# A change to a kernel

A Trainium2 kernel in Tile for eight cores. Each change is traced through the code before it is run; then its result is given, and at the end why.

## The reference

~~~python
import numpy as np
import jax
import jax.numpy as jnp
def _softmax(x, axis=-1):
    return jax.nn.softmax(x, axis=axis)
def _gelu(x):
    return jax.nn.gelu(x, approximate=True)
def _silu(x):
    return jax.nn.silu(x)
def _sigmoid(x):
    return jax.nn.sigmoid(x)
def _layernorm(x, axis=-1, eps=1e-05):
    m = jnp.mean(x, axis=axis, keepdims=True)
    v = jnp.var(x, axis=axis, keepdims=True)
    return (x - m) / jnp.sqrt(v + eps)
def _scatter_add(tgt, idx, src, axis=0):
    return tgt.at[idx].add(src)
def _segment_sum(src, seg, n):
    return jax.ops.segment_sum(src, seg, n)
kernel_name = 'mk_adj_resnorm_d2_adj_r2_c3e8ef'
def setup_float32(seed: int=0):
    np.random.seed(seed)
    _w = jnp.asarray
    def _rec_inputs():
        import jax
        import jax.numpy as jnp
        _gk = jax.random.key(0)
        x = -0.000929 + 1 * jax.random.normal(jax.random.fold_in(_gk, 1), (8192, 128), jnp.float32)
        _a = jax.random.bernoulli(jax.random.fold_in(_gk, 2), 0.000244141, (8192, 8192))
        _a = jnp.logical_or(_a, jnp.swapaxes(_a, -1, -2))
        _a = jnp.logical_or(_a, jnp.eye(8192, dtype=bool))
        _af = _a.astype(jnp.float32)
        _af = _af * jax.random.uniform(jax.random.fold_in(_gk, 3), (8192, 8192), jnp.float32, 0.05, 1)
        adj = _af
        return (x, adj)
    x, adj = _rec_inputs()
    def _L0_gnn_setup():
        import jax, jax.numpy as jnp
        import numpy as np
        OVERFLOW_MARGIN = 1e-08
        N, D, OUT = (4096, 128, 128)
        key = jax.random.key(0)
        k1, k2, k3 = jax.random.split(key, 3)
        values = jax.random.normal(k1, (N, D), dtype=jnp.float32)
        adjacency = jax.random.uniform(k2, (N, N), dtype=jnp.float32)
        W = jax.random.normal(k3, (D, OUT), dtype=jnp.float32) * 0.05
        b = jnp.zeros((OUT,), dtype=jnp.float32)
        return {'values': values, 'adjacency': adjacency, 'W': W, 'b': b}
    _L0_gnn_all = _L0_gnn_setup()
    _L0_gnn_in = {k: v for k, v in _L0_gnn_all.items() if k in ('W', 'b')}
    del _L0_gnn_all
    def _L1_gnn_setup():
        import jax, jax.numpy as jnp
        import numpy as np
        N = 8192
        C = 128
        F = 128
        key = jax.random.key(0)
        k1, k2, k3, k4 = jax.random.split(key, 4)
        X = jax.random.normal(k1, (N, C), dtype=jnp.float32)
        adj = jax.random.uniform(k2, (N, N), dtype=jnp.float32)
        W = jax.random.normal(k3, (C, F), dtype=jnp.float32) * 0.05
        b = jax.random.normal(k4, (F,), dtype=jnp.float32) * 0.05
        return {'X': X, 'adj': adj, 'W': W, 'b': b}
    _L1_gnn_all = _L1_gnn_setup()
    _L1_gnn_in = {k: v for k, v in _L1_gnn_all.items() if k in ('W', 'b')}
    del _L1_gnn_all
    return {'x': x, 'adj': adj, 'L0_gnn_W': _L0_gnn_in['W'], 'L0_gnn_b': _L0_gnn_in['b'], 'L1_gnn_W': _L1_gnn_in['W'], 'L1_gnn_b': _L1_gnn_in['b']}
def reference_float32(x, adj, L0_gnn_W, L0_gnn_b, L1_gnn_W, L1_gnn_b):
    import jax
    import jax.numpy as jnp
    def _L0_gnn_ref(values, adjacency, W, b):
        import jax, jax.numpy as jnp
        import numpy as np
        OVERFLOW_MARGIN = 1e-08
        N, D, OUT = (4096, 128, 128)
        fc_sc = values @ W + b
        d = jnp.sum(adjacency, axis=1)
        d_inv_sqrt = 1.0 / (jnp.sqrt(d) + OVERFLOW_MARGIN)
        laplacian = adjacency * d_inv_sqrt[:, None] * d_inv_sqrt[None, :]
        return laplacian @ fc_sc
    def _L1_gnn_ref(X, adj, W, b):
        import jax, jax.numpy as jnp
        import numpy as np
        N = 8192
        C = 128
        F = 128
        adj_hat = adj + jnp.eye(adj.shape[0], dtype=adj.dtype)
        d_inv_sqrt = 1.0 / jnp.sqrt(jnp.sum(adj_hat, axis=1))
        adj_norm = adj_hat * d_inv_sqrt[:, None] * d_inv_sqrt[None, :]
        out = adj_norm @ (X @ W) + b
        return jax.nn.relu(out)
    x = _layernorm(x + _L0_gnn_ref(x, adj, L0_gnn_W, L0_gnn_b), axis=-1)
    x = _layernorm(x + _L1_gnn_ref(x, adj, L1_gnn_W, L1_gnn_b), axis=-1)
    return x
_drawn_inputs = setup_float32
def setup_float32(seed=0):
    import zlib
    import numpy as np
    out = dict(_drawn_inputs(seed))
    spreads = {'L0_gnn_b': (0.0, 0.1)}
    factors = {}
    for name, (base, spread) in spreads.items():
        noise = np.random.default_rng([zlib.crc32(name.encode()), seed]).standard_normal(out[name].shape)
        drawn = base * np.exp(spread * noise) if base else spread * noise
        out[name] = jnp.asarray(drawn.astype(out[name].dtype))
    for name, factor in factors.items():
        out[name] = (out[name] * factor).astype(out[name].dtype)
    return out
def setup_inputs():
    return {k: jnp.asarray(v).astype(jnp.bfloat16) for k, v in setup_float32(0).items()}
def reference(**inputs):
    out = reference_float32(**{k: v.astype(jnp.float32) for k, v in inputs.items()})
    return jax.tree.map(lambda v: v.astype(jnp.bfloat16), out)
~~~

## The kernel

This version passes the check below.

~~~python
from concourse import mybir
from concourse.masks import make_identity
BF = mybir.dt.bfloat16
F32 = mybir.dt.float32
ACT = mybir.ActivationFunctionType
ALU = mybir.AluOpType
NT = 8
def input_shard_spec():
    return {
        "x": (("core_a", "core_b", "hbm"), None),
        "adj": (("core_a", "core_b", "hbm"), None),
    }
def kernel(tc, ins, outs):
    nc = tc.nc
    x, adj = ins["x"], ins["adj"]
    out = outs[0]
    P = 128
    with (
        tc.sbuf_pool(name="big", bufs=1) as big,
        tc.sbuf_pool(name="work", bufs=3) as work,
        tc.psum_pool(name="acc", bufs=1) as accp,
        tc.psum_pool(name="tp", bufs=2) as tpp,
        tc.psum_pool(name="mm", bufs=2) as mmp,
    ):
        AT = [big.tile([P, 8, 4, P, 2], BF, name=f"AT{t}") for t in range(NT)]
        H0x = [big.tile([P, 2, 8, P], BF, name=f"H0_{k}") for k in range(4)]
        H0 = [H0x[t // 2][:, t % 2] for t in range(NT)]
        OUTM = [big.tile([P, 2, P], BF, name=f"H0m_{k}") for k in range(4)]
        H0m = [OUTM[t // 2][:, t % 2] for t in range(NT)]
        H1x = [big.tile([P, 4, 8, P], BF, name=f"H1_{t}") for t in range(2)]
        H1 = [H1x[t // 4][:, t % 4] for t in range(NT)]
        H1m = [big.tile([P, P], BF, name=f"H1m_{t}") for t in range(NT)]
        OUTR = [h.rearrange("p t c f -> p (t c f)").rearrange("p (c t f) -> p c t f", c=8, t=2) for h in H0x]
        junkA, junkV = (big.tile([P, 2048], BF, name=f"junk{k}") for k in range(2))
        nat_bufs = [big.tile([P, 4096], BF, name=f"nat{k}")[:] for k in range(2)]
        nat_bufs += [h.rearrange("p a c f -> p (a c f)") for h in H1x]
        xs = big.tile([P, NT, P], BF, name="xs")
        fc = big.tile([P, NT, P], F32, name="fc")
        x1f = fc
        w0 = big.tile([P, P], BF, name="w0")
        w1 = big.tile([P, P], BF, name="w1")
        b0 = big.tile([P, P], BF, name="b0")
        b1 = big.tile([P, P], BF, name="b1")
        w1c = big.tile([P, P], BF, name="w1c")
        center = big.tile([P, P], BF, name="center")
        ident = big.tile([P, P], BF, name="ident")
        ident32 = big.tile([P, P], F32, name="ident32")
        fold = big.tile([P, 32], F32, name="fold")
        eps = big.tile([P, 1], F32, name="eps")
        dpart = [big.tile([P, 5], F32, name=f"dp_{t}") for t in range(NT)]
        s0 = big.tile([P, NT], F32, name="s0")
        s1 = big.tile([P, NT], F32, name="s1")
        mv0 = big.tile([P, NT, 2], F32, name="mv0")
        sd0 = big.tile([P, NT], F32, name="sd0")
        rs0 = big.tile([P, NT], F32, name="rs0")
        q0 = big.tile([P, NT], F32, name="q0")
        sq0 = big.tile([P, NT], F32, name="sq0")
        sq1 = big.tile([P, NT], F32, name="sq1")
        acc = [accp.tile([P, 4, P], F32, name=f"acc{k}") for k in range(4)]
        z = lambda i: acc[i % 4][:, i // 4, :]
        with (
            tc.collective(
                replica_groups=[list(range(8))],
                shared_outs=[h[:] for h in H0x + H1x],
                sems=2 * NT + 5,
            ) as cc,
            tc.manual_schedule(),
        ):
            sems = list(cc.sems)
            def bcast_rows(dst, src, sem):
                inc = cc.remote_dma_broadcast_einops(
                    dst, src, remote_sem=sem, repeat="R (a y) f -> S (R y) a f", sizes={"a": 8, "y": 16}
                )
                cc.wait_inc(sem, inc, acquire=[dst])
            def bcast_out(dst, src, sem):
                inc = cc.remote_dma_broadcast_einops(dst, src, remote_sem=sem, repeat="R p f -> S p R f")
                cc.wait_inc(sem, inc, acquire=[dst])
            flat = lambda tile: tile.rearrange("p c t f -> p c (t f)")
            nat = {}
            nat_n = [0]
            def load(t, half, part, gate=None):
                if part == 0:
                    nat_n[0] += 1
                n = nat_bufs[(nat_n[0] - 1) % 4].rearrange("p (j k) -> p j k", j=2)
                v = adj.rearrange("(h j x t) (q k) -> t h q x j k", t=8, h=2, j=2, q=4)[t, half]
                if t < NT - 1:
                    pieces = [(slice(0, 2), q) for q in (2 * part, 2 * part + 1)]
                else:
                    pieces = [(slice(part, part + 1), q) for q in range(4)]
                for j, q in pieces:
                    dma = nc.sync.dma_start(out=n[32 * q : 32 * q + 32, j], in_=v[q][:, j])
                    if gate is not None:
                        tc.add_manual_dep(
                            dma.ins,
                            gate.ins.name,
                            mybir.DependencyInfo(mybir.DependencyClass.Sync, mybir.DependencyReason.DATA),
                            reason="keep the DMA queues short for the exchange",
                        )
                        gate = None
                if part == 1:
                    for j in range(2):
                        nat[t, 2 * half + j] = n[:, j]
            chunks = [(t, half, part) for t in range(NT) for half in range(2) for part in range(2)]
            def load_next(n, gate=None):
                for _ in range(n):
                    if chunks:
                        load(*chunks.pop(0), gate=gate)
                        gate = None
            def transpose(t, gr):
                src = nat[t, gr].bitcast(F32).rearrange("p (s a y b) -> p a b s y", s=2, a=8, b=4)
                dst = AT[t].rearrange("p a b m r -> p (a b m r)").bitcast(F32)
                dst = dst.rearrange("p (a b m) -> p a b m", a=8, b=4)[:, :, :, 32 * gr : 32 * gr + 32]
                nc.vector.transpose(dst, src)
            def dsum(eng, t, gr, lo=0, hi=2048, col=None):
                col = gr if col is None else col
                src = nat[t, gr][:, lo:hi]
                acc_ = dpart[t][:, col : col + 1]
                if eng == "act":
                    nc.scalar.activation(out=junkA[:, lo:hi], in_=src, func=ACT.Copy, accum_out=acc_)
                else:
                    nc.vector.tensor_scalar(
                        out=junkV[:, lo:hi], in0=src, scalar1=1.0, scalar2=0.0, op0=ALU.mult, op1=ALU.add, accum_out=acc_
                    )
            def consume(t):
                dsum("act", t, 0)
                dsum("act", t, 1)
                transpose(t, 0)
                if t < NT - 1:
                    transpose(t, 1)
                if t == 0:
                    constants()
                    first_linear(0)
                    first_linear(1)
                if t < NT - 1:
                    dsum("act", t, 2)
                    dsum("dve", t, 3)
                else:
                    dsum("dve", t, 2)
                    dsum("act", t, 3, 0, 512, 3)
                    dsum("dve", t, 3, 512, 2048, 4)
                    transpose(t, 1)
                transpose(t, 2)
                transpose(t, 3)
                if t == 0:
                    first_bias(0)
                    first_bias(1)
                if t == 1:
                    center_w1()
            dps = {}
            def deg_mm(t):
                ps = mmp.tile([P, 512], F32, name="mm")
                dps[t] = ps[:, :1]
                cols = [0, 1, 3, 2] if t < NT - 1 else [0, 1, 2, 4, 3]
                for n, j in enumerate(cols):
                    gr = min(j, 3)
                    nc.tensor.matmul(
                        ps[32 * gr : 32 * gr + 32, :1],
                        lhsT=fold[:],
                        rhs=dpart[t][:, j : j + 1],
                        start=n < 3 or j == 4 or t < NT - 1,
                        stop=j != 4,
                        skip_group_check=True,
                    )
                dps[t] = ps[:, :1]
            def scales(t):
                c = slice(t, t + 1)
                nc.scalar.activation(out=sq0[:, c], in_=dps[t], func=ACT.Sqrt)
                nc.vector.tensor_scalar(out=sq0[:, c], in0=sq0[:, c], scalar1=1e-8, scalar2=None, op0=ALU.add)
                nc.scalar.activation(out=sq1[:, c], in_=dps[t], func=ACT.Sqrt, bias=1.0)
                nc.vector.reciprocal(s0[:, c], sq0[:, c])
                h = nc.vector.tensor_scalar(out=H0m[t], in0=fc[:, t, :], scalar1=s0[:, c], scalar2=None, op0=ALU.mult)
                bcast_rows(H0[t], H0m[t], sems[t])
                return h
            def inverses(t):
                c = slice(t, t + 1)
                nc.vector.reciprocal(s1[:, c], sq1[:, c])
            def lhsT(i, a, t):
                return AT[i][:, a, t // 2, :, t % 2]
            begun = set()
            left = {i: 64 for i in range(NT)}
            def mmA(i, t):
                for a in range(8):
                    left[i] -= 1
                    nc.tensor.matmul(
                        z(i),
                        lhsT=lhsT(i, a, t),
                        rhs=H0[t][:, a, :],
                        start=i % 4 not in begun,
                        stop=left[i] == 0,
                        skip_group_check=True,
                    )
                    begun.add(i % 4)
            begunB = set()
            leftB = {i: 65 for i in range(NT)}
            def mmB1(i, l, rh):
                leftB[i] -= 1
                nc.tensor.matmul(
                    z(i), lhsT=l, rhs=rh, start=i % 4 not in begunB, stop=leftB[i] == 0, skip_group_check=True
                )
                begunB.add(i % 4)
            nc.gpsimd.dma_start(out=xs[:], in_=x.rearrange("(p t) f -> p t f", t=NT))
            nc.gpsimd.dma_start(out=w0[:], in_=ins["L0_gnn_W"][:, :])
            nc.gpsimd.dma_start(out=b0[:], in_=ins["L0_gnn_b"][:].partition_broadcast(P))
            nc.gpsimd.dma_start(out=w1[:], in_=ins["L1_gnn_W"][:, :])
            nc.gpsimd.dma_start(out=b1[:], in_=ins["L1_gnn_b"][:].partition_broadcast(P))
            load_next(8)
            make_identity(nc, ident[:])
            def constants():
                nc.vector.memset(eps[:], 1e-5)
                nc.vector.tensor_scalar(out=center[:], in0=ident[:], scalar1=-1.0 / P, scalar2=None, op0=ALU.add)
                nc.vector.tensor_reduce(
                    out=fold[:], in_=ident.rearrange("p (g y) -> p y g", g=4), axis=mybir.AxisListType.X, op=ALU.add
                )
                nc.gpsimd.tensor_copy(ident32[:], ident[:])
            fc_ps = []
            def first_linear(h):
                tp = tpp.tile([P, 4, P], BF, name="tp")
                for j in range(4):
                    nc.tensor.transpose(tp[:, j, :], xs[:, 4 * h + j, :], ident[:])
                xT = work.tile([P, 4, P], BF, name="xT")
                nc.scalar.copy(xT[:], tp[:])
                ps = mmp.tile([P, 4, P], F32, name="mm")
                for j in range(4):
                    nc.tensor.matmul(ps[:, j, :], lhsT=xT[:, j, :], rhs=w0[:], start=True, stop=True)
                fc_ps.append(ps)
            def first_bias(h):
                for j in range(4):
                    nc.vector.tensor_tensor(out=fc[:, 4 * h + j, :], in0=fc_ps[h][:, j, :], in1=b0[:], op=ALU.add)
            def center_w1():
                ps = mmp.tile([P, P], F32, name="mm")
                nc.tensor.matmul(ps[:], lhsT=center[:], rhs=w1[:], start=True, stop=True)
                nc.scalar.copy(w1c[:], ps[:])
            def warm(n):
                ps = tpp.tile([P, 512], F32, name="tp")
                for _ in range(n):
                    nc.tensor.matmul(
                        ps[:], lhsT=ident[:], rhs=xs[:, 0:4, :].rearrange("p t f -> p (t f)"), start=True, stop=True
                    )
            for r in range(NT):
                consume(r)
                first = {4: 4, 5: 5, 6: 5, 7: 3}.get(r, 0)
                for i in range(first):
                    mmA(i, r - 1)
                if r == 3:
                    warm(4)
                deg_mm(r)
                gate = scales(r)
                load_next(4, gate if r > 1 else None)
                if r > 0:
                    inverses(r - 1)
                for i in range(first, r):
                    mmA(i, r - 1)
                if 1 <= r < 4:
                    warm(6)
                for t in range(r):
                    mmA(r, t)
            inverses(NT - 1)
            def norm(src, dst_list):
                st = work.tile([P, 6], F32, name="st")
                mv = work.tile([P, 2], F32, name="mv")
                sd = work.tile([P, 1], F32, name="sd")
                rs = work.tile([P, 1], F32, name="rs")
                nc.vector.bn_stats(st[:], src)
                nc.vector.bn_aggr(mv[:], st[:])
                nc.scalar.activation(out=sd[:], in_=mv[:, 1:2], func=ACT.Sqrt, bias=eps[:])
                nc.vector.reciprocal(rs[:], sd[:])
                for eng, dst in dst_list:
                    eng.tensor_scalar(
                        out=dst, in0=src, scalar1=mv[:, 0:1], scalar2=rs[:], op0=ALU.subtract, op1=ALU.mult
                    )
            def ep0_u(i):
                nc.vector.scalar_tensor_tensor(
                    out=x1f[:, i, :], in0=z(i), scalar=s0[:, i : i + 1], in1=xs[:, i, :], op0=ALU.mult, op1=ALU.add
                )
            st0 = {}
            def ep0_stats(i):
                st0[i] = work.tile([P, 6], F32, name="st0")
                nc.vector.bn_stats(st0[i][:], x1f[:, i, :])
            def ep0_aggr(i):
                nc.vector.bn_aggr(mv0[:, i, :], st0[i][:])
                nc.scalar.activation(out=sd0[:, i : i + 1], in_=mv0[:, i, 1:2], func=ACT.Sqrt, bias=eps[:])
            def ep0_recip(i):
                nc.vector.reciprocal(rs0[:, i : i + 1], sd0[:, i : i + 1])
            def ep0_q(i):
                c = slice(i, i + 1)
                nc.vector.tensor_tensor(out=q0[:, c], in0=rs0[:, c], in1=s1[:, c], op=ALU.mult)
            uT = {}
            def ep0_T(i):
                tp = tpp.tile([P, P], F32, name="tp")
                nc.tensor.transpose(tp[:], x1f[:, i, :], ident32[:])
                uT[i] = work.tile([P, P], BF, name="uT")
                nc.scalar.copy(uT[i][:], tp[:])
            def ep0_W(i):
                ps = mmp.tile([P, P], F32, name="mm")
                nc.tensor.matmul(ps[:], lhsT=uT[i][:], rhs=w1c[:], start=True, stop=True)
                nc.scalar.activation(out=H1m[i][:], in_=ps[:], func=ACT.Copy, scale=q0[:, i : i + 1])
                bcast_rows(H1[i], H1m[i][:], sems[NT + i])
            def ep0_x1(i):
                nc.gpsimd.tensor_scalar(
                    out=x1f[:, i, :],
                    in0=x1f[:, i, :],
                    scalar1=mv0[:, i, 0:1],
                    scalar2=rs0[:, i : i + 1],
                    op0=ALU.subtract,
                    op1=ALU.mult,
                )
            def l1_set(t, rows):
                for i in rows:
                    for a in range(8):
                        mmB1(i, lhsT(i, a, t), H1[t][:, a, :])
            STEPS = [(ep0_u, 0), (ep0_aggr, 2), (ep0_stats, 1), (ep0_T, 1), (ep0_recip, 3), (ep0_q, 4), (ep0_W, 4)]
            def step(k):
                for f, lag in STEPS:
                    if 0 <= k - lag < NT:
                        f(k - lag)
            for k in range(NT):
                mmA(k, NT - 1)
                step(k)
            late = list(range(NT, NT + 4))
            step(late.pop(0))
            for t in range(4):
                for i in range(NT):
                    l1_set(t, [i])
                    if i % 2 and late:
                        step(late.pop(0))
                    if t == 3:
                        mmB1(i, ident[:], H1m[i][:])
            for i in range(NT):
                ep0_x1(i)
            def ep1(i):
                v = work.tile([P, P], F32, name="u")
                w = work.tile([P, P], F32, name="w")
                nc.vector.scalar_tensor_tensor(
                    out=v[:], in0=z(i), scalar=s1[:, i : i + 1], in1=b1[:], op0=ALU.mult, op1=ALU.add
                )
                nc.vector.scalar_tensor_tensor(
                    out=w[:], in0=v[:], scalar=0.0, in1=x1f[:, i, :], op0=ALU.max, op1=ALU.add
                )
                norm(w[:], [(nc.vector, OUTM[i // 2][:, i % 2, :])])
            ov = out.rearrange("(c p t) f -> p c (t f)", c=8, t=NT)
            for i in range(NT):
                for t in range(4, NT):
                    for a in range(8):
                        mmB1(i, lhsT(i, a, t), H1[t][:, a, :])
                ep1(i)
                k = i // 2
                if i >= NT - 2:
                    bcast_out(OUTR[k][:, :, i % 2, :], OUTM[k][:, i % 2, :], sems[2 * NT + i - 3])
                elif i % 2 == 1:
                    bcast_out(flat(OUTR[k]), OUTM[k].rearrange("p t f -> p (t f)"), sems[2 * NT + k])
                if i % 2 == 1:
                    nc.sync.dma_start(out=ov[:, :, 256 * k : 256 * k + 256], in_=flat(OUTR[k]))
~~~

## The check

Each version is built for the chip and then run in the instruction-level simulator with its race detector on. The run must end, and the outputs must be finite and agree with the reference within bounds. A version can fail by a data race, a semaphore race, a deadlock, NaN or inf, wrong values, a read of memory that it has not written, or a refusal by the build. The simulator fills memory that was never written with NaN and refuses most reads of bytes that still belong to an earlier tile. Tile gives a tile its slot at its first write; tiles of one tag take their slots in the order in which the code first writes them, while other ready work may be reordered; a deadlock over slots is found when the kernel is built.

## Change 1, to the kernel above

~~~diff
--- before.py
+++ after.py
@@ -4,6 +4,7 @@
 F32 = mybir.dt.float32
 ACT = mybir.ActivationFunctionType
 ALU = mybir.AluOpType
+NAT_ORDER = (0, 1, 2, 3, 0, 1, 2, 3, 0, 2, 3, 1, 2, 3, 0, 1)
 NT = 8
 def input_shard_spec():
     return {
@@ -31,7 +32,9 @@
         H1 = [H1x[t // 4][:, t % 4] for t in range(NT)]
         H1m = [big.tile([P, P], BF, name=f"H1m_{t}") for t in range(NT)]
         OUTR = [h.rearrange("p t c f -> p (t c f)").rearrange("p (c t f) -> p c t f", c=8, t=2) for h in H0x]
-        junkA, junkV = (big.tile([P, 2048], BF, name=f"junk{k}") for k in range(2))
+        junkV = big.tile([P, 2048], BF, name="junkV")[:]
+        junkA32 = big.tile([P, 1024], F32, name="junkA")[:]
+        junkA = junkA32.bitcast(BF)
         nat_bufs = [big.tile([P, 4096], BF, name=f"nat{k}")[:] for k in range(2)]
         nat_bufs += [h.rearrange("p a c f -> p (a c f)") for h in H1x]
         xs = big.tile([P, NT, P], BF, name="xs")
@@ -81,7 +84,7 @@
             def load(t, half, part, gate=None):
                 if part == 0:
                     nat_n[0] += 1
-                n = nat_bufs[(nat_n[0] - 1) % 4].rearrange("p (j k) -> p j k", j=2)
+                n = nat_bufs[NAT_ORDER[nat_n[0] - 1]].rearrange("p (j k) -> p j k", j=2)
                 v = adj.rearrange("(h j x t) (q k) -> t h q x j k", t=8, h=2, j=2, q=4)[t, half]
                 if t < NT - 1:
                     pieces = [(slice(0, 2), q) for q in (2 * part, 2 * part + 1)]
@@ -111,8 +114,7 @@
                 dst = AT[t].rearrange("p a b m r -> p (a b m r)").bitcast(F32)
                 dst = dst.rearrange("p (a b m) -> p a b m", a=8, b=4)[:, :, :, 32 * gr : 32 * gr + 32]
                 nc.vector.transpose(dst, src)
-            def dsum(eng, t, gr, lo=0, hi=2048, col=None):
-                col = gr if col is None else col
+            def dsum(eng, t, gr, col, lo=0, hi=2048):
                 src = nat[t, gr][:, lo:hi]
                 acc_ = dpart[t][:, col : col + 1]
                 if eng == "act":
@@ -121,9 +123,13 @@
                     nc.vector.tensor_scalar(
                         out=junkV[:, lo:hi], in0=src, scalar1=1.0, scalar2=0.0, op0=ALU.mult, op1=ALU.add, accum_out=acc_
                     )
+            def sums(t):
+                if t < NT - 1:
+                    return [(0, 0), (1, 1), (4, 2), (3, 3), (2, 2)]
+                return [(0, 0), (1, 1), (2, 2), (4, 3), (3, 3)]
             def consume(t):
-                dsum("act", t, 0)
-                dsum("act", t, 1)
+                dsum("act", t, 0, 0)
+                dsum("act", t, 1, 1)
                 transpose(t, 0)
                 if t < NT - 1:
                     transpose(t, 1)
@@ -132,15 +138,16 @@
                     first_linear(0)
                     first_linear(1)
                 if t < NT - 1:
-                    dsum("act", t, 2)
-                    dsum("dve", t, 3)
+                    dsum("act", t, 2, 2, 0, 1536)
+                    dsum("dve", t, 2, 4, 1536, 2048)
+                    dsum("dve", t, 3, 3)
+                    transpose(t, 2)
+                    transpose(t, 3)
                 else:
-                    dsum("dve", t, 2)
-                    dsum("act", t, 3, 0, 512, 3)
-                    dsum("dve", t, 3, 512, 2048, 4)
+                    dsum("dve", t, 2, 2)
+                    dsum("act", t, 3, 3, 0, 512)
+                    dsum("dve", t, 3, 4, 512, 2048)
                     transpose(t, 1)
-                transpose(t, 2)
-                transpose(t, 3)
                 if t == 0:
                     first_bias(0)
                     first_bias(1)
@@ -149,6 +156,18 @@
             dps = {}
             def deg_mm(t):
                 ps = mmp.tile([P, 512], F32, name="mm")
+                dps[t] = ps[:, :1]
+                seen = set()
+                for col, gr in sums(t):
+                    nc.tensor.matmul(
+                        ps[32 * gr : 32 * gr + 32, :1],
+                        lhsT=fold[:],
+                        rhs=dpart[t][:, col : col + 1],
+                        start=gr not in seen,
+                        stop=True,
+                        skip_group_check=True,
+                    )
+                    seen.add(gr)
                 dps[t] = ps[:, :1]
                 cols = [0, 1, 3, 2] if t < NT - 1 else [0, 1, 2, 4, 3]
                 for n, j in enumerate(cols):
@@ -191,7 +210,7 @@
                     )
                     begun.add(i % 4)
             begunB = set()
-            leftB = {i: 65 for i in range(NT)}
+            leftB = {i: 64 for i in range(NT)}
             def mmB1(i, l, rh):
                 leftB[i] -= 1
                 nc.tensor.matmul(
@@ -252,8 +271,11 @@
                     mmA(i, r - 1)
                 if 1 <= r < 4:
                     warm(6)
-                for t in range(r):
-                    mmA(r, t)
+                if r < NT - 1:
+                    for t in range(r):
+                        mmA(r, t)
+            transpose(NT - 1, 2)
+            transpose(NT - 1, 3)
             inverses(NT - 1)
             def norm(src, dst_list):
                 st = work.tile([P, 6], F32, name="st")
@@ -314,8 +336,12 @@
                     if 0 <= k - lag < NT:
                         f(k - lag)
             for k in range(NT):
+                if k == NT - 1:
+                    for t in range(NT - 1):
+                        mmA(k, t)
                 mmA(k, NT - 1)
                 step(k)
+            own = junkA32.rearrange("p (t f) -> p t f", t=NT)
             late = list(range(NT, NT + 4))
             step(late.pop(0))
             for t in range(4):
@@ -323,15 +349,17 @@
                     l1_set(t, [i])
                     if i % 2 and late:
                         step(late.pop(0))
-                    if t == 3:
-                        mmB1(i, ident[:], H1m[i][:])
             for i in range(NT):
                 ep0_x1(i)
+                nc.gpsimd.tensor_scalar(
+                    out=own[:, i, :], in0=H1m[i][:], scalar1=s1[:, i : i + 1], scalar2=None, op0=ALU.mult
+                )
+                nc.gpsimd.tensor_tensor(out=own[:, i, :], in0=own[:, i, :], in1=b1[:], op=ALU.add)
             def ep1(i):
                 v = work.tile([P, P], F32, name="u")
                 w = work.tile([P, P], F32, name="w")
                 nc.vector.scalar_tensor_tensor(
-                    out=v[:], in0=z(i), scalar=s1[:, i : i + 1], in1=b1[:], op0=ALU.mult, op1=ALU.add
+                    out=v[:], in0=z(i), scalar=s1[:, i : i + 1], in1=own[:, i, :], op0=ALU.mult, op1=ALU.add
                 )
                 nc.vector.scalar_tensor_tensor(
                     out=w[:], in0=v[:], scalar=0.0, in1=x1f[:, i, :], op0=ALU.max, op1=ALU.add
~~~

### Trace

1. The hunks, in order.
 - `NAT_ORDER`: 16 slot numbers, used by `load` in place of `(nat_n[0] - 1) % 4`. It touches `nat0`, `nat1` and `H1x[0]`, `H1x[1]`.
 - `junkA`: now a bf16 view of F32 tile `junkA32` [128,1024].
 - `dsum`, `sums`, `consume`: `col` is an argument. For t<7, group 2 splits into column 2 (0..1536, ACT) and column 4 (1536..2048, DVE). For t=7, transposes 2 and 3 leave `consume`.
 - `deg_mm`: a new loop over `sums(t)` is put before the old `cols` loop. No old line is deleted.
 - `leftB`: 65 becomes 64.
 - Round loop: `mmA(7, t)` for t<7 moves to k=7 of the later loop; `transpose(7, 2)` and `transpose(7, 3)` come after the rounds.
 - Epilogue: the `ident` matmul goes. Two GpSimd instructions per i write `own`, a view of `junkA32`, and `ep1` reads it.

2. Does each load go to a buffer whose old contents are consumed? The load number is 2t+half. `load_next(8)` takes 8 chunks, which is t=0 and 1; then round r's `load_next(4, ...)` loads t=r+2, after `consume(r)` and before `consume(r+1)`.
 - Start: t=0 in 0,1; t=1 in 2,3.
 - r=0: t=2, numbers 4,5, slots 0,1; t=0 is consumed. Clean.
 - r=1: t=3, numbers 6,7, slots 2,3; t=1 is consumed. Clean.
 - r=2: t=4, numbers 8,9, slots 0 and 2. Slot 2 holds t=3 half 0, which `consume(3)` reads only in the next round.

3. What does that overwrite do? `nat[t, 2 * half + j] = n[:, j]` makes `nat[3,0]` and `nat[3,1]` views of slot 2. In program order the t=4 half 1 DMA comes after the t=3 load and before the reads by `dsum("act", 3, 0, 0)` and `transpose(3, 0)`. Tile tracks that order: the second DMA waits for the first, and the reads wait for the second. There is no unordered pair, but `AT[3]` groups 0 and 1 and `dpart[3]` columns 0 and 1 come from t=4's rows. This is a loss of data on every schedule.

4. The remaining trips. r=3: t=5, numbers 10,11, slots 3 and 1, while t=4 is live in 0 and 2: clean. r=4: t=6, numbers 12,13, slots 2 and 3, while t=5 half 0 is live in slot 3: overwritten too, so `nat[5,0]` and `nat[5,1]` show t=6 half 1. r=5: t=7, numbers 14,15, slots 0,1, while t=6 is in 2,3: clean.

5. Can the overwrite be a deadlock? The t=4 load's gate is the `H0m[2]` instruction of `scales(2)`, which does not depend on t=3's data. The DMA proceeds. No cycle.

6. `deg_mm` for t<7. The new loop yields quadrant 2 as `(4, 2)` with start, then `(2, 2)` without: the full sum. The old loop follows on the same `ps`: `cols = [0, 1, 3, 2]`, with `start=n < 3 or j == 4 or t < NT - 1` true for all. At j=2, `gr` is 2, so rows 64..95 are overwritten with column 2 alone. The Trainium skill's PSUM page says a first matmul clears the has-written bits of the bank and quadrants it writes and then overwrites. Column 4 is lost, so every group-2 row of t=0..6 lacks columns 1536..2048 of each quarter in its degree: a quarter of the adjacency.

7. `deg_mm` at t=7. The old `cols` is `[0, 1, 2, 4, 3]`; j=4 starts quadrant 3 and j=3 accumulates. The result is right. Matmuls start and complete in program order on TensorE, so the two loops raise no conflict among themselves.

8. How large is step 6? A row has its diagonal and about four other entries, each in 0.05..1. Losing a quarter changes many degrees strongly. Some rows have all their entries in the lost part and get degree 0. Does that make inf? `sq0` becomes 0+1e-8 and `s0` about 1e8. The first layer's row can reach about 1e16, its variance about 1e32, below the F32 limit near 3e38. `rs0` is about 1e-16 and `q0` scales the product back. `sq1` is sqrt(0+1). All remain finite.

9. Are peers' writes into `H1x` safe with t=7 transposed late? t=7 sits in slots 0 and 1, `nat0` and `nat1`, not in `H1x`. The last local reads of slots 2 and 3 are t=6's, before `scales(7)` on DVE, and t=6's ACT sums are ahead of the ACT sqrt of t=7. A peer sends `H1m` only after `mmA(0, 7)` has `H0[7]` from this core. Closed by that exchange.

10. `mmA(7, ...)` at k=7. `begun` already holds bank 3 from i=3, so z(7) starts with bits clear and accumulates; `left[7]` goes 64 to 0 in 8 times 8. `transpose(7, 2)` and `(7, 3)` are ahead in program order, so `AT[7]` is complete. `ep0_u(3)` reads the same bank at k=3; Tile serialises same-bank accesses by two engines. `l1_set(0, [0])` follows `ep0_u(7)`, so no unread z loses its value.

11. `own`. The 1024 F32 columns split as 8 by 128. Its writers run on GpSimd from SBUF operands `H1m`, `s1`, `b1`, legal there, with no PSUM. The last `junkA` write is the t=7 sum, long before and tracked on the same tile. `ep1` reads after both writes, same index i. The algebra is s1·z + s1·H1m + b1, which equals the old value; the identity matmul's removal matches `leftB` at 64. The second GpSimd op reads the same partitions, so each core reads its own part.

12. `dsum` calls. Every call passes `col`, and `dpart` has 5 columns; column 4 is written for all t before `deg_mm`. `junkA[:, lo:hi]` stays within 2048 bf16. Bytes are unchanged: 4 KiB for each junk tile. No refusal is seen.

13. Ranking. Two faults are certain on every schedule: the overwritten slots for t=3 and t=5 (steps 2 to 4), and the old degree loop replacing the split sum (step 6). Both leave finite numbers with all accesses ordered. The forecast is wrong values, with a small chance that an extreme scale gives inf.

Verdict before the run: it gives wrong values (chance of passing: 2 in 100).

### Result

The version gave wrong values.

~~~text
AssertionError: relative error 2.605072e-01 > 2e-2
assert 0.2605072309630755 < 0.02
~~~

## Why change 1 failed

Another version passed the same check. Against the failing version:

~~~diff
--- before.py
+++ after.py
@@ -4,7 +4,7 @@
 F32 = mybir.dt.float32
 ACT = mybir.ActivationFunctionType
 ALU = mybir.AluOpType
-NAT_ORDER = (0, 1, 2, 3, 0, 1, 2, 3, 0, 2, 3, 1, 2, 3, 0, 1)
+NAT_ORDER = (4, 5, 0, 1) + (2, 3, 0, 1) * 3
 NT = 8
 def input_shard_spec():
     return {
@@ -37,6 +37,7 @@
         junkA = junkA32.bitcast(BF)
         nat_bufs = [big.tile([P, 4096], BF, name=f"nat{k}")[:] for k in range(2)]
         nat_bufs += [h.rearrange("p a c f -> p (a c f)") for h in H1x]
+        nat_bufs += [AT[7].rearrange("p a b m r -> p (a b m r)")[:, 4096 * k : 4096 * k + 4096] for k in range(2)]
         xs = big.tile([P, NT, P], BF, name="xs")
         fc = big.tile([P, NT, P], F32, name="fc")
         x1f = fc
@@ -125,7 +126,7 @@
                     )
             def sums(t):
                 if t < NT - 1:
-                    return [(0, 0), (1, 1), (4, 2), (3, 3), (2, 2)]
+                    return [(0, 0), (1, 1), (3, 3), (4, 2), (2, 2)]
                 return [(0, 0), (1, 1), (2, 2), (4, 3), (3, 3)]
             def consume(t):
                 dsum("act", t, 0, 0)
@@ -169,18 +170,6 @@
                     )
                     seen.add(gr)
                 dps[t] = ps[:, :1]
-                cols = [0, 1, 3, 2] if t < NT - 1 else [0, 1, 2, 4, 3]
-                for n, j in enumerate(cols):
-                    gr = min(j, 3)
-                    nc.tensor.matmul(
-                        ps[32 * gr : 32 * gr + 32, :1],
-                        lhsT=fold[:],
-                        rhs=dpart[t][:, j : j + 1],
-                        start=n < 3 or j == 4 or t < NT - 1,
-                        stop=j != 4,
-                        skip_group_check=True,
-                    )
-                dps[t] = ps[:, :1]
             def scales(t):
                 c = slice(t, t + 1)
                 nc.scalar.activation(out=sq0[:, c], in_=dps[t], func=ACT.Sqrt)
@@ -264,7 +253,7 @@
                     warm(4)
                 deg_mm(r)
                 gate = scales(r)
-                load_next(4, gate if r > 1 else None)
+                load_next(4, gate if r > 2 else None)
                 if r > 0:
                     inverses(r - 1)
                 for i in range(first, r):
~~~

Two faults, each present on every schedule, leave finite wrong numbers; the message does not split the 0.2605 between them.

First, `NAT_ORDER` puts t=4 into slots 0 and 2. `load_next(4, ...)` of round 2 issues that load before `consume(3)`, while slot 2 still holds t=3 half 0. So `nat[3,0]` and `nat[3,1]` deliver rows of t=4 to `AT[3]` and `dpart[3]`. Round 4 does the same to t=5 half 0, overwritten in slot 3 by t=6 half 1. All accesses are ordered, so no race is reported.

Second, the old `cols` loop follows the new one on the same `ps`. For t<7, j=2 has `start` true and rewrites rows 64 to 95 with column 2 alone. Column 4, which is 512 of each 2048 columns, leaves the degree.

The deciding rules are the load order in the code and the PSUM page's `first_mm` overwrite. The base kernel was protected by rotation modulo 4, and by a column 2 that held the whole sum.

The repaired `NAT_ORDER`, with two buffers in `AT[7]`, loads t=r+2 only over consumed or unused slots. Deleting the `cols` loop keeps the split sum. Both are cures. By the same rules a chip would give wrong values too (not run).

The trace in hindsight. Steps 2 to 4 and step 6 decided it: the slot tables recount to overwrites of t=3 half 0 and t=5 half 0 only, and `start` is true for all four entries of `cols` when t<7. The passing version has neither fault. The result agrees with step 8 and settles the small chance of inf that step 13 left: the check reported a finite relative error, not inf. Step 5's doubt about a deadlock is settled too, since the run ended. How much each fault contributed was not run.

To carry over. When a buffer rotation becomes a hand-written table, lay each load's slot beside the tiles not yet consumed at that point. When a sum is split over a new column, check that no older accumulation loop still restarts the same PSUM rows.
